# Multi-pass graph attention over edges with node projections and batch statistics

A Trainium2 kernel in raw Bass, and a series of changes to it. Each change is traced through the code, then its result is given.

For each attention pass, `edge_pass` walks `nb` iterations of `RING` = 8 items, held as `QS` = 4 batches of `BATCH` = 2 items with `SLOTS` = 8 edges each. The sync engine loads `meta` and `rec` for a batch, GPSIMD gathers table rows into `got`, VectorE forms logits against a running maximum in `c.M`, and ScalarE takes the exponentials. The weighted rows go to `wrow`, TensorE sums the eight slots of an item into one of two PSUM accumulators by identity matmuls, and VectorE rescales the running sum and adds the accumulator to it. In L3a VectorE weights two heads and ScalarE the other two, and one accumulator `A` is turned into the mean of heads for each tile. Semaphores such as `batch_done`, `taken` and `acc_done` order the engines; those from `c.pass_sems` are shared by all passes, so their thresholds carry an offset of `nb * n_pass`.

## The inputs

The reference program's inputs, by name, type and shape:

~~~text
x: float32 [6250, 128]
src: int32 [106250]
dst: int32 [106250]
edge_attr_128: float32 [106250, 128]
L0_gnn_Wq: float32 [128, 128]
L0_gnn_Wk: float32 [128, 128]
L0_gnn_Wv: float32 [128, 128]
L0_gnn_Wnode: float32 [128, 128]
L0_gnn_Wedge: float32 [8, 128]
L0_gnn_Wgate: float32 [8, 128]
L1_gnn_W: float32 [128, 128]
L1_gnn_att_src: float32 [4, 32]
L1_gnn_att_dst: float32 [4, 32]
L2_gnn_W_src: float32 [128, 128]
L2_gnn_W_dst: float32 [128, 128]
L2_gnn_att: float32 [4, 32]
L2_gnn_bias: float32 [128]
L2_gnn_bn_gamma: float32 [128]
L2_gnn_bn_beta: float32 [128]
L3_gnn_Wq: float32 [64, 128]
L3_gnn_bq: float32 [64]
L3_gnn_Wk: float32 [64, 128]
L3_gnn_bk: float32 [64]
L3_gnn_Wv: float32 [64, 128]
L3_gnn_bv: float32 [64]
~~~

## The kernel

This version passes the check below. Parts that the changes do not touch are left out, as marked.

~~~python
from contextlib import ExitStack
import concourse.bass as bass
from concourse import mybir
F32 = mybir.dt.float32
BF16 = mybir.dt.bfloat16
I32 = mybir.dt.int32
ALU = mybir.AluOpType
ACT = mybir.ActivationFunctionType
X_AXIS = mybir.AxisListType.X
P = 128
N = 6250
E = 106250
F = 128
T = -(-N // P)
NPAD = T * P
LAST = N - (T - 1) * P
GT = 7
NG = T // GT
SLOTS = 8
RING = 8
BATCH = 2
QS = RING // BATCH
BJ = BATCH * SLOTS
BUCKETS = 64
BLK = 250
NBLK = E // BLK
O_W = F + 8
LIST_W = 112
CAP = P * LIST_W
REC = 36
FIRST_AT = BJ
MASK_AT = 20
MASKED = -3.0e38
LOWEST = -1.0e37
# ... lines 35 to 37 left out
ER = 10
E_MAIN = E // P // ER * ER
ESTEPS = E_MAIN // ER
FS = 6
E_TAIL = E - P * E_MAIN
# ... lines 43 to 47 left out
def build(nc, x, src, dst, edge_attr, w, out):
    ctx = ExitStack()
    with ctx:
        c = Core()
        c.nc = nc
        def sb(name, shape, dt=F32, where=ctx):
            return where.enter_context(nc.sbuf_tensor(name, shape, dt))
        def sem(name, where=ctx):
            return where.enter_context(nc.semaphore(name))
# ... lines 57 to 59 left out
        def dram(name, shape, dt=F32):
            return nc.dram_tensor(name, shape, dt).ap()
# ... lines 62 to 112 left out
def constants(c):
    nc = c.nc
    iota_done, made = c.sem("iota_done"), c.sem("const_made")
    with nc.Block() as block:
        @block.gpsimd
        def _(pool):
            nc.gpsimd.iota(c.slot[:], pattern=[[1, SLOTS]], base=0, channel_multiplier=0,
                           allow_small_or_imprecise_dtypes=True)
            nc.gpsimd.iota(c.diag[:], pattern=[[1, P]], base=0, channel_multiplier=-1,
                           allow_small_or_imprecise_dtypes=True).then_inc(iota_done, 1)
        @block.vector
        def _(dve):
            nc.vector.memset(c.ones[:], 1.0)
            nc.vector.memset(c.valid[:], 0.0)
            nc.vector.memset(c.eps[:], 1e-5)
            dve.drain()
            nc.vector.memset(c.valid[0:LAST - LAST % 32, :], 1.0)
            dve.wait_ge(iota_done, 1)
            nc.vector.tensor_scalar(c.ident[:], c.diag[:], 0.0, None, ALU.is_equal)
            dve.drain()
            nc.vector.tensor_reduce(c.valid[96:P, 0:1], c.ident[96:P, 0:LAST], X_AXIS, ALU.add)
            dve.drain()
            nc.vector.tensor_scalar(c.valid[96:P, :], c.ones[96:P, :], c.valid[96:P, 0:1], None,
                                    ALU.mult).then_inc(made, 1)
PE_DEGREES = 18
PE_COUNTS = 20
PE_TALLEST = 36
PE_BEFORE = 43
CHUNKS = 7
WIN_EVERY = 4
def prepare(c):
    nc, w, sem = c.nc, c.w, c.sem
    with ExitStack() as local:
        sb = lambda n, s, d=F32: c.sb(n, s, d, local)
        ps = lambda n, s: local.enter_context(nc.psum_tensor(n, s, F32))
# ... lines 148 to 174 left out
        B, CH = BUCKETS, BUCKETS * T // CHUNKS
# ... lines 176 to 202 left out
        LW = LIST_W
# ... lines 204 to 230 left out
        HI = RING // 2
# ... lines 232 to 239 left out
        with nc.Block() as block:
            @block.sync
            def _(sp):
# ... lines 243 to 245 left out
                sp.dma_start(c.samples_d, c.dst.rearrange("(b r) -> r b", r=BLK)[0:1, :],
                             allow_slow_non_contiguous=True).then_inc(heads_out, 16)
                sp.wait_ge(heads_out, 16)
                sp.dma_start(heads[:], c.samples_d.to_broadcast([P, NBLK])).then_inc(heads_in, 16)
                sp.dma_start(c.src_pad[0:E].rearrange("(a b) -> a b", a=50),
                             c.src.rearrange("(a b) -> a b", a=50)).then_inc(pads, 16)
# ... lines 252 to 261 left out
                def gate_windows(steps, end):
                    for par in range(2):
                        sp.wait_ge(res_out[par], res_count(steps, par))
                    sp.dma_start(c.gate_win[at:end, :], bass.AP(c.edge_gate.tensor, 16 * at, [[16, end - at], [1, 16 * SLOTS]])).then_inc(gwins, 16)
                    return end
                for i in range(2, ESTEPS):
# ... lines 268 to 278 left out
            def _(pe):
                def degrees():
                    pe.wait_ge(mats, 1)
                    nc.tensor.matmul(pn, up1[:], c.start[:], start=True, stop=False)
                    nc.tensor.matmul(pn, up127[:], nxt[:], start=False, stop=True).then_inc(shifted, 1)
                def counts(k):
                    if k == 0:
# ... lines 286 to 289 left out
                    nc.tensor.matmul(pc[0][:, 0:CH], ones_b[:], part, start=True, stop=True)
                    nc.tensor.matmul(pc[1][:, 0:CH], below[:], part, start=True, stop=True).then_inc(counted, 1)
                def tallest():
                    pe.wait_ge(ids_done, 1)
                    nc.tensor.transpose(pt, c.deg[:], c.ident[:]).then_inc(tr, 1)
                    pe.wait_ge(dj_done, 1)
                    nc.tensor.matmul(pj, c.ones[0:T, :], dj[:].rearrange("a b t -> a (b t)"), start=True, stop=True).then_inc(bcast, 1)
                def rows_before():
                    pe.wait_ge(rows_done, 1)
                    nc.tensor.matmul(pcum, before[:], cum[:, LW // RING - 1, :], start=True, stop=True).then_inc(rows_sum, 1)
                beside = {PE_DEGREES: degrees, PE_TALLEST: tallest, PE_BEFORE: rows_before}
                pe.wait_ge(w_in, 48)
                nc.tensor.transpose(pT[0][:, 0, 0:16], w_eg[:], c.ident[0:16, 0:16])
                nc.tensor.transpose(pT[0][:, 1, 0:E_TAIL], tailf[0:E_TAIL, :], c.ident[0:E_TAIL, 0:E_TAIL]).then_inc(w_ready, 1)
                pe.wait_ge(w_t, 1)
                nc.tensor.matmul(pO[0][0:E_TAIL, 0, :], featT[:, 0, 0, 0:E_TAIL], w_egT[:], start=True, stop=True).then_inc(w_ready, 1)
                def project_step(i):
                    pe.wait_ge(tr_copied, 3 * (i + 1))
# ... lines 308 to 361 left out
            def _(pool):
# ... lines 363 to 392 left out
                pool.wait_ge(meta_done, 1)
                pool.dma_start(c.meta_d[0:CAP // BATCH, :].rearrange("(p w) (i c) -> p (w i) c", p=P, i=BATCH), meta[:]).then_inc(meta_out, 16)
                pool.wait_ge(meta_out, 16)
                nb = body_count(c, pool)
# ... lines 397 to 427 left out
            def _(dve):
# ... lines 429 to 481 left out
                v.tensor_tensor(hot[:], cls_io[:].unsqueeze(2).to_broadcast([P, B, T]),
                                cls[:].unsqueeze(1).to_broadcast([P, B, T]), ALU.is_equal).then_inc(hot_done, 1)
                for k in range(CHUNKS):
                    dve.wait_ge(counted, k + 1)
# ... lines 486 to 563 left out
                def offsets(b, h):
# ... lines 565 to 572 left out
                    v.tensor_scalar(off[:, half], offf[:, half], float(E), None, ALU.min).then_inc(off_done, 1)
                def record(b, h, again):
                    if again:
                        dve.wait_ge(rec_out[h], b * 16)
# ... lines 577 to 593 left out
                with dve.Fori(1, nb) as b:
# ... lines 595 to 598 left out
                    record(b, 1, True)
def held(c, eng):
    eng.sem_inc(c.passed, 1)
def body_count(c, eng):
    return eng.value_load(c.bodies[0:1, 0:1], min_val=1, max_val=CAP // RING)
# ... lines 604 to 607 left out
WT_W = KQ3 + F
PROJECTED = {0: (Q0, 3 * F), 1: (W1, F + 8), 2: (SRC2, 2 * F + 8), 3: (KQ3, F)}
TABLE_W = [2 * F, F + 4, F + 4, 64 + F, F + 1]
def load_weights(c):
# ... lines 612 to 620 left out
    with ExitStack() as local:
# ... lines 622 to 625 left out
        pw = local.enter_context(nc.psum_tensor("pw", [P, 8, F], F32))
        with nc.Block() as block:
            @block.sync
            def _(sp):
                for i, name in enumerate(("L0_gnn_Wq", "L0_gnn_Wv", "L0_gnn_Wk", "L0_gnn_Wnode", "L1_gnn_W")):
                    sp.dma_start(raw[:, i, :], w[name]).then_inc(w_in, 16)
                sp.dma_start(raw[0:64, 5, :], w["L3_gnn_Wk"]).then_inc(w_in, 16)
                sp.dma_start(raw[64:P, 5, :], w["L3_gnn_Wq"]).then_inc(w_in, 16)
                sp.dma_start(c.wt[:, SRC2:SRC2 + F], w["L2_gnn_W_src"]).then_inc(w_in, 16)
                sp.dma_start(c.wt[:, DST2:DST2 + F], w["L2_gnn_W_dst"]).then_inc(w_in, 16)
                n = 9
                row = lambda v: v.rearrange("(a b) -> a b", a=1)
                flat = lambda v: row(v.rearrange("h d -> (h d)"))
                for to, of in ((att1[:, 0, :], flat(w["L1_gnn_att_src"])), (att1[:, 1, :], flat(w["L1_gnn_att_dst"])),
                               (c.att2[:], flat(w["L2_gnn_att"])), (c.bias[:], row(w["L2_gnn_bias"])),
                               (c.gamma[:], row(w["L2_gnn_bn_gamma"])), (c.beta[:], row(w["L2_gnn_bn_beta"])),
                               (c.bkq[:, 0:64], row(w["L3_gnn_bk"])), (c.bkq[:, 64:F], row(w["L3_gnn_bq"]))):
                    sp.dma_start(to, of.to_broadcast(list(to.shape))).then_inc(w_in, 16)
                    n += 1
                sp.wait_ge(w_in, 16 * n)
            @block.tensor
            def _(pe):
                pe.wait_ge(w_in, 16 * 17)
                for i in range(6):
                    mm = nc.tensor.transpose(pw[:, i, :], raw[:, i, :], c.ident[:])
                mm.then_inc(turned, 1)
            @block.vector
            def _(dve):
                v = nc.vector
                dve.wait_ge(turned, 1)
                v.tensor_copy(c.wt[:, 0:5 * F].rearrange("p (a f) -> p a f", f=F), pw[:, 0:5, :])
                v.tensor_copy(c.wt[:, KQ3:KQ3 + F], pw[:, 5, :])
                v.tensor_scalar(c.att2_relu[:], c.att2[:], 0.8, None, ALU.mult)
                v.tensor_tensor(tmp[:, 0:2, :], pw[:, 4, :].unsqueeze(1).to_broadcast([P, 2, F]), att1[:], ALU.mult)
                v.tensor_tensor(tmp[:, 2, :], c.wt[:, SRC2:SRC2 + F], c.att2[:], ALU.mult)
                v.tensor_tensor(tmp[:, 3, :], c.wt[:, DST2:DST2 + F], c.att2[:], ALU.mult)
                dve.drain()
                v.tensor_reduce(dots[:].rearrange("p a h -> p (a h)"), tmp[:].rearrange("p a (h d) -> p (a h) d", h=4), X_AXIS, ALU.add)
                dve.drain()
                v.tensor_copy(c.wt[:, W1 + F:W1 + F + 8], dots[:, 0:2, :].rearrange("p a h -> p (a h)"))
                v.tensor_scalar(c.wt[:, SRC2 + F:SRC2 + F + 4], dots[:, 2, :], 0.2, None, ALU.mult)
                v.tensor_scalar(c.wt[:, DST2 + F:DST2 + F + 4], dots[:, 3, :], 0.2, None, ALU.mult)
def project(c, layer):
    nc = c.nc
    last = layer == 5
    R = 0 if last else TABLE_W[layer]
# ... lines 672 to 675 left out
    BANKS, EARLY = 5, 4
    with ExitStack() as local:
        sb = lambda n, s, d=F32: c.sb(tag + n, s, d, local)
        ps = lambda n, s: local.enter_context(nc.psum_tensor(tag + n, s, F32))
# ... lines 680 to 690 left out
        with nc.Block() as block:
            @block.gpsimd
            def _(pool):
                if last:
                    for i in range(T):
                        n = LAST if i == T - 1 else P
                        if i % GT == 0:
                            pool.wait_ge(closed, NG * (layer - 1) + i // GT + 1)
                        pool.indirect_dma_start(out=c.out, out_offset=bass.IndirectOffsetOnAxis(ap=c.ids[0:n, i:i + 1], axis=0),
                                                in_=c.X[0:n, i, :], in_offset=None).then_inc(c.y_out, 16)
                    pool.wait_ge(c.y_out, 16 * T)
                    return
                with pool.Fori(0, NG) as g:
                    G = g + NG * layer
                    nc.gpsimd.tensor_copy(c.id_st[:], c.ids[:, bass.ds(g * GT, GT)])
                    pool.drain()
                    for k in range(GT):
                        pool.wait_ge(rows_done, G * GT + (k + 2))
                        held(c, pool)
                        pool.indirect_dma_start(out=c.tab[layer], out_offset=bass.IndirectOffsetOnAxis(ap=c.id_st[:, k:k + 1], axis=0),
                                                in_=st[:, k, :], in_offset=None).then_inc(scat, 16)
                    pool.wait_ge(scat, (G + 1) * (16 * GT))
                    pool.sem_inc(stage_free, 1)
            if products:
                @block.tensor
                def _(pe):
                    def turn(G, k):
                        if k == 0:
                            pe.wait_ge(staged, G + 1)
                        if k >= 2:
                            pe.wait_ge(copied, G * GT + (k - 1))
                        nc.tensor.transpose(pX[k % 2][:, 0:F], xg[:, k, :], c.ident[:]).then_inc(turned, 1)
                    if first:
                        pe.sem_inc(mm_done, 1)
                    with pe.Fori(0, NG) as g:
                        G = g + NG * layer
                        turn(G, 0)
                        for k in range(GT):
                            if k + 1 < GT:
                                turn(G, k + 1)
                            pe.wait_ge(copied, G * GT + (k + 1))
                            pe.wait_ge(rows_done, G * GT + (1 + max(0, k - BANKS + 1)))
                            nc.tensor.matmul(pW[k % BANKS][:, 0:width], xT[:, k % 2, :], c.wt[:, col:col + width],
                                             start=True, stop=True).then_inc(mm_done, 1)
            if products or closes:
                @block.scalar
                def _(act):
# ... lines 738 to 744 left out
                    def tiles(g, a, b):
                        G = g + NG * layer
# ... lines 747 to 765 left out
            def _(dve):
# ... lines 767 to 771 left out
                def group(a, g):
                    return a[:, bass.ds(g * GT, GT), :]
                def at(a, t, n, n0=0):
                    return a[:, bass.ds(t, 1), n0:n0 + n].rearrange("p a f -> p (a f)")
                def wide(a):
                    return a[:].unsqueeze(2).to_broadcast([P, GT, F])
                def close_sums(g):
                    x = group(c.X, g)
                    if layer == 4:
# ... lines 781 to 785 left out
                        dve.drain()
                        v.tensor_reduce(var[:], tmp[:], X_AXIS, ALU.add).then_inc(summed, 1)
                        return
                    if layer == 2:
# ... lines 790 to 824 left out
                    dve.drain()
                    v.tensor_reduce(var[:], tmp[:], X_AXIS, ALU.add).then_inc(summed, 1)
                def close(g):
                    dve.wait_ge(rooted, g + (NG * (layer - 1) + 1))
# ... lines 829 to 838 left out
                def rows(g):
                    G = g + NG * layer
# ... lines 841 to 844 left out
                    for k in range(GT):
# ... lines 846 to 850 left out
                        W = pW[k % BANKS]
# ... lines 852 to 904 left out
def flat_rows(c):
    return c.O[:, 0:T * F].rearrange("p (t f) -> p t f", f=F)
def node_product(c):
    nc = c.nc
    with ExitStack() as local:
        ps = lambda n, s: local.enter_context(nc.psum_tensor(n, s, F32))
# ... lines 911 to 915 left out
        H, D = 8, F // 8
        with nc.Block() as block:
            @block.vector
            def _(dve):
                v = nc.vector
                o = sums_view(c, H).rearrange("p t (h d) -> p (t h) d", h=H)
                r = c.rs[:].rearrange("p t h -> p (t h)")
                v.tensor_scalar(r, o[:, :, D], 1e-30, None, ALU.max)
                dve.drain()
                v.reciprocal(r, r)
                dve.drain()
                def stage(g):
                    a, b = g * GT * H, (g + 1) * GT * H
                    v.tensor_tensor(og[:, g % 2, :, :].rearrange("p t (h d) -> p (t h) d", h=H), o[:, a:b, 0:D],
                                    r[:, a:b].unsqueeze(2).to_broadcast([P, GT * H, D]), ALU.mult).then_inc(staged, 1)
                def take(g):
                    for h, (a, b) in enumerate(((0, 4), (4, GT))):
                        x = c.X[:, g * GT + a:g * GT + b, :]
                        dve.wait_ge(mm_done, g * GT + b)
                        v.tensor_tensor(x, x, pW[(2 * g + h) % 4][:, 0:b - a, :], ALU.add).then_inc(taken, 1)
                stage(0)
                for g in range(NG):
                    if g + 1 < NG:
                        if g >= 1:
                            dve.wait_ge(turned, g * GT)
                        stage(g + 1)
                    take(g)
            @block.tensor
            def _(pe):
                def turn(n):
                    if n % GT == 0:
                        pe.wait_ge(staged, n // GT + 1)
                    if n >= 2:
                        pe.wait_ge(copied, n - 1)
                    nc.tensor.transpose(pX[n % 2][:, 0:F], og[:, n // GT % 2, n % GT, :], c.ident[:]).then_inc(turned, 1)
                turn(0)
                for n in range(T):
                    if n + 1 < T:
                        turn(n + 1)
                    pe.wait_ge(copied, n + 1)
                    half = 2 * (n // GT) + (n % GT >= 4)
                    if half >= 4:
                        pe.wait_ge(taken, half - 3)
                    nc.tensor.matmul(pW[half % 4][:, n % GT % 4, :], oT[:, n % 2, :], c.wt[:, NODE0:NODE0 + F],
                                     start=True, stop=True).then_inc(mm_done, 1)
            @block.scalar
            def _(act):
                for n in range(T):
                    act.wait_ge(turned, n + 1)
                    if n >= 2:
                        act.wait_ge(mm_done, n - 1)
                    nc.scalar.copy(oT[:, n % 2, :], pX[n % 2][:, 0:F]).then_inc(copied, 1)
def batch_statistics(c):
    nc = c.nc
    full = [P, T, F]
    with ExitStack() as local:
        mean = c.sb("mean", [P, F], F32, local)
        sd = c.sb("sd", [P, F], F32, local)
        pm = local.enter_context(nc.psum_tensor("pm", [P, F], F32))
        pv = local.enter_context(nc.psum_tensor("pv", [P, F], F32))
# ... lines 976 to 978 left out
        with nc.Block() as block:
            @block.vector
            def _(dve):
                v = nc.vector
                H, D = 4, F // 4
                o = sums_view(c, H).rearrange("p t (h d) -> p (t h) d", h=H)
                r = c.rs[:].rearrange("p t h -> p (t h)")[:, 0:T * H]
                v.tensor_scalar(r, o[:, :, D], 1e-30, None, ALU.max)
                dve.drain()
                v.reciprocal(r, r)
                dve.drain()
                for a, b in zip(cuts, cuts[1:]):
                    k = c.K[:, a:b, :]
                    v.tensor_tensor(k.rearrange("p t (h d) -> p (t h) d", h=H), o[:, a * H:b * H, 0:D],
                                    r[:, a * H:b * H].unsqueeze(2).to_broadcast([P, (b - a) * H, D]), ALU.mult)
                    dve.drain()
                    v.tensor_tensor(k, k, over_tiles(c.bias[:], [P, b - a, F]), ALU.add).then_inc(rows_done, 1)
                dve.wait_ge(summed, 1)
                v.tensor_scalar(mean[:], pm[:], 1.0 / N, None, ALU.mult)
                dve.drain()
                for a, b in zip(cuts, cuts[1:]):
                    v.tensor_tensor(c.K[:, a:b, :], c.K[:, a:b, :], over_tiles(mean[:], [P, b - a, F]), ALU.subtract).then_inc(centred, 1)
                dve.wait_ge(rooted, 1)
                v.reciprocal(sd[:], sd[:])
                dve.drain()
                v.tensor_tensor(c.gamma[:], sd[:], c.gamma[:], ALU.mult)
            @block.tensor
            def _(pe):
                def sum_nodes(to, rows, ready, done):
                    for n, (a, b) in enumerate(zip(cuts, cuts[1:])):
                        pe.wait_ge(ready, n + 1)
                        for t in range(a, b):
                            mm = nc.tensor.matmul(to[:], (c.valid if t == T - 1 else c.ones)[:], rows[:, t, :],
                                                  start=t == 0, stop=t == T - 1)
                    mm.then_inc(done, 1)
                sum_nodes(pm, c.K, rows_done, summed)
                sum_nodes(pv, flat_rows(c), squared, var_sum)
            @block.scalar
            def _(act):
                sq = flat_rows(c)
                for n, (a, b) in enumerate(zip(cuts, cuts[1:])):
                    act.wait_ge(centred, n + 1)
                    nc.scalar.activation(sq[:, a:b, :], c.K[:, a:b, :], ACT.Square).then_inc(squared, 1)
                act.wait_ge(var_sum, 1)
                nc.scalar.activation(sd[:], pv[:], ACT.Sqrt, bias=c.eps[:], scale=1.0 / N).then_inc(rooted, 1)
HEADS = {"L0": 8, "L1": 4, "L2": 4, "L3a": 4, "L3c": 1}
TABLE = {"L0": 0, "L1": 1, "L2": 2, "L3a": 3, "L3c": 4}
PASSES = ["L0", "L1", "L2", "L3a", "L3c"]
def sums_view(c, H, more=0):
    w = F + H + more
    return c.O[:, 0:T * w].rearrange("p (t w) -> p t w", w=w)
def edge_pass(c, kind):
    nc = c.nc
    H, tab = HEADS[kind], c.tab[TABLE[kind]]
    R = TABLE_W[TABLE[kind]]
    D = F // H
    tag = kind + "_"
    grand = kind == "L3a"
    rows_at = 64 if grand else F if kind == "L0" else 0
    W = 4 * F if grand else F + H + (kind == "L3c")
    C = 5 if kind == "L3c" else H
    with ExitStack() as local:
        sb = lambda n, s, d=F32: c.sb(tag + n, s, d, local)
        meta = sb("meta", [1, QS, BATCH * 4], I32)
        rec = sb("rec", [P, QS, REC], I32)
        got = sb("got", [P, QS, BJ, R])
        gate = sb("gate", [P, QS, BJ, 16]) if kind == "L0" else None
        raw = sb("raw", [P, QS, BJ, 4]) if kind in ("L3a", "L3c") else None
        prod = sb("prod", [P, BJ, 64 if grand else F]) if kind in ("L0", "L2", "L3a") else None
        wrow = sb("wrow", [P, BATCH, SLOTS, W])
        lg = sb("lg", [P, QS, BJ + BATCH, C])
        ex = sb("ex", [P, QS, BJ + BATCH, C])
        wt = sb("w", [P, BJ, max(H, 4)])
        watt = sb("watt", [P, BJ])
# ... lines 1053 to 1055 left out
        A = sb("A", [P, W]) if grand else None
        collapse = sb("col", [P, W]) if grand else None
        rS = sb("rS", [P, H])
        acc = [local.enter_context(nc.psum_tensor(tag + f"acc{i}", [P, 512], F32)) for i in range(BATCH)]
        got_in = [c.sem(tag + f"got{q}") for q in range(QS)]
        raw_out = [c.sem(tag + f"ro{q}") for q in range(QS)] if kind == "L3a" else None
        raw_in = [c.sem(tag + f"ri{q}") for q in range(QS)] if kind == "L3c" else None
        raw_done = c.sem(tag + "rd") if kind == "L3a" else None
        z_done, relu_done = (c.sem(tag + "z"), c.sem(tag + "relu")) if kind == "L2" else (None, None)
        rec_in, batch_done, lg_done, ex_done, w_done, acc_done, taken = c.pass_sems
        n_pass = PASSES.index(kind)
        maskf = rec[:].bitcast(F32)
        O = flat_rows(c) if grand else sums_view(c, H, 1 if kind == "L3c" else 0)
        last_meta = sb("last_meta", [1, 2, BATCH * 4], I32)
        on_act = 2 if grand else 0
        act_w_done = c.sem(tag + "aw") if grand else None
        m0 = 4 if kind == "L3c" else 0
        with nc.Block() as block:
            @block.vector
            def _(dve):
                v = nc.vector
                v.memset(got[:], 0.0)
                v.memset(lg[:], 0.0)
                v.memset(wrow[:], 0.0)
                if kind not in ("L1", "L2"):
                    v.memset(c.O[:], 0.0)
                    v.memset(c.M[:, :, m0:m0 + H], LOWEST)
                if grand:
                    v.memset(c.S[:], 0.0)
                    v.memset(A[:], 0.0)
        with nc.Block() as block:
            @block.sync
            def _(sp):
                nb = body_count(c, sp)
                with sp.Fori(0, nb) as b:
                    for q in range(QS):
                        s = b * QS + q
                        sp.wait_ge(batch_done, (b + nb * n_pass) * QS + (q + 1))
                        if grand:
                            held(c, sp)
                            sp.wait_ge(act_w_done, b * RING + (q + 1) * BATCH)
                        sp.dma_start(meta[:, q, :], c.meta_d[bass.ds(s, 1), :]).then_inc(rec_in[q], 16)
                        sp.dma_start(rec[:, q, :], c.rec_d[bass.ds(s, 1), :, :].rearrange("o p c -> (o p) c")).then_inc(rec_in[q], 16)
                        if kind == "L3c":
                            sp.dma_start(raw[:, q, :, :].rearrange("p j h -> p (j h)"),
                                         c.logit_d[bass.ds(s, 1), :, :].rearrange("o p c -> (o p) c")).then_inc(raw_in[q], 16)
            @block.gpsimd
            def _(pool):
                nb = body_count(c, pool)
                with pool.Fori(0, nb) as b:
                    for q in range(QS):
                        pool.wait_ge(rec_in[q], (b + nb * n_pass) * 32 + 32)
                        held(c, pool)
                        for i in range(BATCH):
                            used = pool.value_load(meta[0:1, q, 4 * i + 1:4 * i + 2], min_val=0, max_val=SLOTS)
                            if kind == "L0":
                                pool.indirect_dma_start(out=gate[:, q, i * SLOTS:(i + 1) * SLOTS, :].rearrange("p j h -> p (j h)"),
                                                        out_offset=None, in_=c.gate_win,
                                                        in_offset=bass.IndirectOffsetOnAxis(ap=rec[:, q, FIRST_AT + i:FIRST_AT + i + 1], axis=0)
                                                        ).then_inc(got_in[q], 16)
                            for j in range(i * SLOTS, (i + 1) * SLOTS):
                                with pool.If(used > j - i * SLOTS):
                                    pool.indirect_dma_start(out=got[:, q, j, :], out_offset=None, in_=tab,
                                                            in_offset=bass.IndirectOffsetOnAxis(ap=rec[:, q, j:j + 1], axis=0)).then_inc(got_in[q], 16)
            @block.scalar
            def _(act):
                nb = body_count(c, act)
                if kind == "L3a":
                    act.sem_inc(act_w_done, RING)
                    for q in range(QS):
                        act.sem_inc(raw_out[q], 16)
                with act.Fori(0, nb) as b:
                    for q in range(QS):
                        if kind == "L2":
                            act.wait_ge(z_done, b * QS + (q + 1))
                            nc.scalar.activation(prod[:], prod[:], ACT.Relu).then_inc(relu_done, 1)
                        if kind == "L3a":
                            act.wait_ge(raw_done, b * QS + (q + 1))
                            act.dma_start(c.logit_d[bass.ds(b * QS + q, 1), :, :].rearrange("o p c -> (o p) c"),
                                          raw[:, q, :, :].rearrange("p j h -> p (j h)")).then_inc(raw_out[q], 16)
                        act.wait_ge(lg_done, (b + nb * n_pass) * QS + (q + 1))
                        nc.scalar.activation(ex[:, q, :, :], lg[:, q, :, :], ACT.Exp).then_inc(ex_done, 1)
                        if grand:
                            act.wait_ge(ex_done, (b + nb * n_pass) * QS + (q + 1))
                            for i in range(BATCH):
                                act.wait_ge(taken, (b + nb * n_pass) * RING + (i + 1 + q * BATCH))
                                held(c, act)
                                for j in range(SLOTS):
                                    for h in range(H - on_act, H):
                                        at_j = i * SLOTS + j
                                        done = nc.scalar.mul(wrow[:, i, j, h * F:(h + 1) * F], got[:, q, at_j, rows_at:rows_at + F],
                                                             ex[:, q, at_j, h:h + 1])
                                done.then_inc(act_w_done, 1)
                if kind == "L3a":
                    for q in range(QS):
                        act.wait_ge(raw_out[q], nb * 16 + 16)
                    held(c, act)
            @block.tensor
            def _(pe):
                if n_pass == 0:
                    pe.sem_inc(acc_done, RING)
                nb = body_count(c, pe)
                with pe.Fori(0, nb) as b:
                    for u in range(RING):
                        pe.wait_ge(taken, (b + nb * n_pass) * RING + (u + 1))
                        pe.wait_ge(w_done, (b + nb * n_pass) * RING + (u + 1))
                        if grand:
                            pe.wait_ge(act_w_done, b * RING + (RING + u + 1))
                        for j in range(SLOTS):
                            mm = nc.tensor.matmul(acc[u % BATCH][:, 0:W], c.ident[:], wrow[:, u % BATCH, j, :],
                                                  start=(j == 0), stop=(j == SLOTS - 1))
                        mm.then_inc(acc_done, 1)
            @block.vector
            def _(dve):
                v = nc.vector
                if n_pass == 0:
                    dve.sem_inc(batch_done, QS)
                    dve.sem_inc(taken, BATCH)
                nb = body_count(c, dve)
                tiles = {}
                def at(a, q, i, n, n0=0):
                    return a[:, bass.ds(tiles[q][i], 1), n0:n0 + n].rearrange("p a f -> p (a f)")
                def over(ap, n=SLOTS):
                    return ap.unsqueeze(1).to_broadcast([ap.shape[0], n, ap.shape[1]])
                def item(i):
                    return slice(i * SLOTS, (i + 1) * SLOTS)
                def arrive(b, q):
                    dve.wait_ge(rec_in[q], (b + nb * n_pass) * 32 + 32)
                    if kind == "L3c":
                        dve.wait_ge(raw_in[q], b * 16 + 16)
                    if kind == "L3a":
                        dve.wait_ge(raw_out[q], b * 16 + 16)
                    held(c, dve)
                    tiles[q] = [dve.value_load(meta[0:1, q, 4 * i:4 * i + 1], min_val=0, max_val=T - 1) for i in range(BATCH)]
                    gathers = dve.value_load(meta[0:1, q, 3:4], min_val=1, max_val=CAP * SLOTS)
                    dve.wait_ge(got_in[q], (gathers + (b + 1) * BATCH) * 16 if kind == "L0" else gathers * 16)
                def logits(b, q):
                    l = lg[:, q, 0:BJ, m0:m0 + H]
                    mask = maskf[:, q, MASK_AT:MASK_AT + BJ]
                    wide = mask.unsqueeze(2).to_broadcast([P, BJ, H])
                    G = got[:, q, :, :]
                    if kind == "L0":
                        for i in range(BATCH):
                            v.tensor_tensor(prod[:, item(i), :], G[:, item(i), 0:F], over(at(c.K, q, i, F)), ALU.mult)
                        dve.drain()
                        v.tensor_reduce(l, prod[:].rearrange("p j (h d) -> p j h d", h=H), X_AXIS, ALU.add)
                        dve.drain()
                        v.tensor_scalar(l, l, 5.0, -5.0, ALU.min, ALU.max)
# ... lines 1204 to 1233 left out
                    else:
                        for i in range(BATCH):
                            v.tensor_tensor(lg[:, q, item(i), 0:4], raw[:, q, item(i), :], over(at(c.M, q, i, 4)), ALU.subtract)
                            v.scalar_tensor_tensor(lg[:, q, item(i), 4], G[:, item(i), F], c.g[:, bass.ds(tiles[q][i], 1)],
                                                   mask[:, item(i)], ALU.add, ALU.add)
                    dve.drain()
                    v.tensor_reduce(mx[:], l.rearrange("p (i j) h -> p i h j", i=BATCH), X_AXIS, ALU.max)
                    dve.drain()
                    for i in range(BATCH):
                        M = at(c.M, q, i, H, m0)
# ... lines 1244 to 1248 left out
                        dve.drain()
                    to = lg[:, q, 0:BJ, m0:m0 + H].rearrange("p (i j) h -> p i j h", i=BATCH)
                    v.tensor_tensor(to, l.rearrange("p (i j) h -> p i j h", i=BATCH),
                                    mnew[:].unsqueeze(2).to_broadcast([P, BATCH, SLOTS, H]), ALU.subtract).then_inc(lg_done, 1)
                def weights(b, q):
                    dve.wait_ge(ex_done, (b + nb * n_pass) * QS + (q + 1))
                    held(c, dve)
                    e = ex[:, q, 0:BJ, m0:m0 + H]
                    if kind == "L0":
                        v.tensor_tensor(wt[:], e, gate[:, q, :, 8:16], ALU.mult)
                        dve.drain()
                    if kind == "L3c":
                        for i in range(BATCH):
                            v.tensor_tensor(wt[:, item(i), :], ex[:, q, item(i), 0:4], over(at(c.rs, q, i, 4)), ALU.mult)
                        dve.drain()
                        v.tensor_reduce(watt[:], wt[:], X_AXIS, ALU.add)
                        dve.drain()
                        v.tensor_tensor(watt[:], watt[:], ex[:, q, 0:BJ, 4], ALU.mult)
                        dve.drain()
                    if grand:
                        v.tensor_reduce(psum_s[:], e.rearrange("p (i j) h -> p i h j", i=BATCH), X_AXIS, ALU.add)
                def weigh(b, q, i):
                    x = got[:, q, item(i), rows_at:rows_at + F]
                    to = wrow[:, i, :, :]
                    ei = ex[:, q, item(i), m0:m0 + H]
                    if grand:
                        n = H - on_act
                        v.tensor_tensor(to[:, :, 0:n * F].rearrange("p j (h f) -> p j h f", h=n), x.unsqueeze(2).to_broadcast([P, SLOTS, n, F]),
                                        ei[:, :, 0:n].unsqueeze(3).to_broadcast([P, SLOTS, n, F]), ALU.mult).then_inc(w_done, 1)
                        s = at(c.S, q, i, H)
                        v.tensor_tensor(s, s, ex[:, q, BJ + i, :], ALU.mult)
                        dve.drain()
                        v.tensor_tensor(s, s, psum_s[:, i, :], ALU.add)
                        dve.drain()
                    elif kind == "L3c":
                        v.tensor_copy(to[:, :, F], ex[:, q, item(i), 4])
                        v.tensor_copy(to[:, :, F + 1], watt[:, item(i)])
                        v.tensor_tensor(to[:, :, 0:F], x, watt[:, item(i)].unsqueeze(2).to_broadcast([P, SLOTS, F]),
                                        ALU.mult).then_inc(w_done, 1)
                    else:
                        parts = to.rearrange("p j (h d) -> p j h d", h=H)
                        a = wt[:, item(i), :] if kind == "L0" else ei
                        v.tensor_copy(parts[:, :, :, D], ei)
                        v.tensor_tensor(parts[:, :, :, 0:D], x.rearrange("p j (h d) -> p j h d", h=H),
                                        a.unsqueeze(3).to_broadcast([P, SLOTS, H, D]), ALU.mult).then_inc(w_done, 1)
                def release():
                    dve.drain().then_inc(batch_done, 1)
                def add_up(b, q, i, after=None):
                    corr = ex[:, q, BJ + i, m0:m0 + H]
                    if grand:
                        o, n = A[:].rearrange("p (h d) -> p h d", h=H), F
                        v.tensor_scalar(rS[:], at(c.S, q, i, H), 1e-16, float(H), ALU.add, ALU.mult)
                    elif kind == "L3c":
                        o, n = at(O, q, i, W).unsqueeze(1), W
                    else:
                        o, n = at(O, q, i, W).rearrange("p (h d) -> p h d", h=H), D + 1
                    v.tensor_tensor(o, o, corr.unsqueeze(2).to_broadcast([P, H, n]), ALU.mult)
                    dve.drain()
                    if grand:
                        v.reciprocal(rS[:], rS[:])
                    dve.wait_ge(acc_done, (b + nb * n_pass) * RING + (RING + q * BATCH + i + 1))
                    v.tensor_tensor(o, o, acc[i][:, 0:W].rearrange("p (h d) -> p h d", h=H), ALU.add).then_inc(taken, 1)
                    dve.drain()
                    if grand and after is None:
                        mean_of_heads(q, i)
                    elif grand:
                        with dve.If(tiles[q][i] < after):
                            mean_of_heads(q, i)
                def mean_of_heads(q, i):
                    v.tensor_tensor(collapse[:].rearrange("p (h f) -> p h f", h=H), A[:].rearrange("p (h d) -> p h d", h=H),
                                    rS[:].unsqueeze(2).to_broadcast([P, H, F]), ALU.mult)
                    v.tensor_copy(at(c.rs, q, i, H), rS[:])
                    dve.drain()
                    v.tensor_reduce(at(O, q, i, F), collapse[:].rearrange("p (h f) -> p f h", h=H), X_AXIS, ALU.add)
                    dve.drain()
                def add_rows(b, q):
                    for i in range(BATCH):
                        last = v.tensor_tensor(prod[:, item(i), :], got[:, q, item(i), 0:F], over(at(c.K, q, i, F)), ALU.add)
                    last.then_inc(z_done, 1)
                def finish(b, q, again=True):
                    weights(b, q)
                    weigh(b, q, 0)
                    if q >= 1:
                        add_up(b, q - 1, 1, tiles[q][0])
                    elif again:
                        add_up(b - 1, QS - 1, 1, tiles[0][0])
                    weigh(b, q, 1)
                    release()
                def old_tiles():
                    for n in range(2):
                        tiles[QS - 2 + n] = [dve.value_load(last_meta[0:1, n, 4 * i:4 * i + 1], min_val=0, max_val=T - 1) for i in range(BATCH)]
                def body(b, again):
                    for q in range(QS):
                        arrive(b, q)
                        if q >= QS - 2:
                            v.tensor_copy(last_meta[:, q - QS + 2, :], meta[:, q, :])
                        if kind == "L2":
                            add_rows(b, q)
                        if q >= 1:
                            finish(b, q - 1, again)
                            logits(b, q)
                            add_up(b, q - 1, 0, tiles[q - 1][1])
                        else:
                            if again:
                                held(c, dve)
                                old_tiles()
                                finish(b - 1, QS - 1)
                            logits(b, q)
                            if again:
                                add_up(b - 1, QS - 1, 0, tiles[QS - 1][1])
                body(0, False)
                with dve.Fori(1, nb) as b:
                    body(b, True)
                old_tiles()
                finish(nb - 1, QS - 1)
                add_up(nb - 1, QS - 1, 0)
                add_up(nb - 1, QS - 1, 1)
_INS = ("x", "src", "dst", "edge_attr_128")
def kernel(**inputs):
    import numpy as np
    import concourse.bacc as bacc
    from concourse.bass_utils import run_bass_kernel_spmd
    nc = bacc.Bacc("TRN2", target_bir_lowering=False, num_devices=1)
    arrays, aps = {}, {}
    for name in inputs:
        a = np.ascontiguousarray(inputs[name])
        arrays["in_" + name] = a
        aps[name] = nc.dram_tensor("in_" + name, a.shape, mybir.dt.from_np(a.dtype), kind="ExternalInput").ap()
    out = nc.dram_tensor("out_x", (N, F), F32, kind="ExternalOutput").ap()
# ... lines 1378 to 1381 left out
~~~

## The check

Each version is built for the chip and then run in the instruction-level simulator with its race detector on. The run must end, and the outputs must be finite and agree with the reference within bounds. A version can fail by a data race (a PSUM bank conflict among them), a semaphore race, a deadlock, NaN or inf, wrong values, a read of memory that it has not written, or a refusal by the build. The simulator fills memory that was never written with NaN and refuses most reads of bytes that still belong to an earlier tile.

## Change 1, to the kernel above

~~~diff
--- before.py
+++ after.py
@@ -1325,44 +1325,29 @@
                     for i in range(BATCH):
                         last = v.tensor_tensor(prod[:, item(i), :], got[:, q, item(i), 0:F], over(at(c.K, q, i, F)), ALU.add)
                     last.then_inc(z_done, 1)
-                def finish(b, q, again=True):
+                def finish(b, q):
                     weights(b, q)
                     weigh(b, q, 0)
                     if q >= 1:
-                        add_up(b, q - 1, 1, tiles[q][0])
-                    elif again:
-                        add_up(b - 1, QS - 1, 1, tiles[0][0])
+                        add_up(b, q - 1, 1)
                     weigh(b, q, 1)
                     release()
-                def old_tiles():
-                    for n in range(2):
-                        tiles[QS - 2 + n] = [dve.value_load(last_meta[0:1, n, 4 * i:4 * i + 1], min_val=0, max_val=T - 1) for i in range(BATCH)]
-                def body(b, again):
+                with dve.Fori(0, nb) as b:
                     for q in range(QS):
                         arrive(b, q)
-                        if q >= QS - 2:
-                            v.tensor_copy(last_meta[:, q - QS + 2, :], meta[:, q, :])
                         if kind == "L2":
                             add_rows(b, q)
+                        if kind != "L2" and q == 0:
+                            logits(b, q)
                         if q >= 1:
-                            finish(b, q - 1, again)
+                            finish(b, q - 1)
+                        if kind == "L2" or q >= 1:
                             logits(b, q)
-                            add_up(b, q - 1, 0, tiles[q - 1][1])
-                        else:
-                            if again:
-                                held(c, dve)
-                                old_tiles()
-                                finish(b - 1, QS - 1)
-                            logits(b, q)
-                            if again:
-                                add_up(b - 1, QS - 1, 0, tiles[QS - 1][1])
-                body(0, False)
-                with dve.Fori(1, nb) as b:
-                    body(b, True)
-                old_tiles()
-                finish(nb - 1, QS - 1)
-                add_up(nb - 1, QS - 1, 0)
-                add_up(nb - 1, QS - 1, 1)
+                        if q >= 1:
+                            add_up(b, q - 1, 0)
+                    finish(b, QS - 1)
+                    add_up(b, QS - 1, 0)
+                    add_up(b, QS - 1, 1)
 _INS = ("x", "src", "dst", "edge_attr_128")
 def kernel(**inputs):
     import numpy as np
~~~

The vector loop of edge_pass runs from 0 to nb and completes its last batch inside the same iteration, so last_meta, old_tiles and the tile comparison passed to add_up fall out of use. Two things are to be checked: whether the waits on batch_done, taken and acc_done can all be met in the new order, and whether mean_of_heads, run for every item, leaves each tile's final O and c.rs correct.

`batch_done` starts at `QS` = 4, so its wait before loading batch (b, q) needs the release of batch q one iteration earlier; in L3a the wait on `act_w_done`, which starts at `RING` = 8, needs ScalarE's products of that same earlier batch. Each iteration now calls `finish` for q = 0 to 3 and makes its four releases itself. `taken` starts at 2, so item u's matmuls, and ScalarE's L3a products, need the takes of items 0 to u − 2. The `add_up` calls still run in the order u = 0 to 7: item 5 is taken inside `finish(b, QS - 1)` before `weigh(b, q, 1)` prepares item 7, and items 6 and 7 follow. Each `acc_done` wait stands after its own item's `weigh`, and ScalarE issues `ACT.Exp` before products that wait on `taken`. Every wait can be met.

`A` is one accumulator for all tiles, and the kernel above, but for its last two items, writes a mean only where `tiles[q][i] < after`, so items already arrive in rising tile order. An extra `mean_of_heads` writes only its own tile's `O` and `c.rs`, which that tile's next item overwrites. At a tile's last item, `A` and `c.S` hold complete sums, and the closing `dve.drain()` precedes any reuse of `collapse`.

Verdict: it passes the check.

Result: the version passed the check.

## Change 2, on top of change 1

~~~diff
--- before.py
+++ after.py
@@ -1091,9 +1091,6 @@
                     for q in range(QS):
                         s = b * QS + q
                         sp.wait_ge(batch_done, (b + nb * n_pass) * QS + (q + 1))
-                        if grand:
-                            held(c, sp)
-                            sp.wait_ge(act_w_done, b * RING + (q + 1) * BATCH)
                         sp.dma_start(meta[:, q, :], c.meta_d[bass.ds(s, 1), :]).then_inc(rec_in[q], 16)
                         sp.dma_start(rec[:, q, :], c.rec_d[bass.ds(s, 1), :, :].rearrange("o p c -> (o p) c")).then_inc(rec_in[q], 16)
                         if kind == "L3c":
@@ -1121,7 +1118,6 @@
             def _(act):
                 nb = body_count(c, act)
                 if kind == "L3a":
-                    act.sem_inc(act_w_done, RING)
                     for q in range(QS):
                         act.sem_inc(raw_out[q], 16)
                 with act.Fori(0, nb) as b:
@@ -1135,32 +1131,17 @@
                                           raw[:, q, :, :].rearrange("p j h -> p (j h)")).then_inc(raw_out[q], 16)
                         act.wait_ge(lg_done, (b + nb * n_pass) * QS + (q + 1))
                         nc.scalar.activation(ex[:, q, :, :], lg[:, q, :, :], ACT.Exp).then_inc(ex_done, 1)
-                        if grand:
-                            act.wait_ge(ex_done, (b + nb * n_pass) * QS + (q + 1))
-                            for i in range(BATCH):
-                                act.wait_ge(taken, (b + nb * n_pass) * RING + (i + 1 + q * BATCH))
-                                held(c, act)
-                                for j in range(SLOTS):
-                                    for h in range(H - on_act, H):
-                                        at_j = i * SLOTS + j
-                                        done = nc.scalar.mul(wrow[:, i, j, h * F:(h + 1) * F], got[:, q, at_j, rows_at:rows_at + F],
-                                                             ex[:, q, at_j, h:h + 1])
-                                done.then_inc(act_w_done, 1)
                 if kind == "L3a":
                     for q in range(QS):
                         act.wait_ge(raw_out[q], nb * 16 + 16)
                     held(c, act)
             @block.tensor
             def _(pe):
-                if n_pass == 0:
-                    pe.sem_inc(acc_done, RING)
                 nb = body_count(c, pe)
                 with pe.Fori(0, nb) as b:
                     for u in range(RING):
                         pe.wait_ge(taken, (b + nb * n_pass) * RING + (u + 1))
                         pe.wait_ge(w_done, (b + nb * n_pass) * RING + (u + 1))
-                        if grand:
-                            pe.wait_ge(act_w_done, b * RING + (RING + u + 1))
                         for j in range(SLOTS):
                             mm = nc.tensor.matmul(acc[u % BATCH][:, 0:W], c.ident[:], wrow[:, u % BATCH, j, :],
                                                   start=(j == 0), stop=(j == SLOTS - 1))
@@ -1272,9 +1253,8 @@
                     to = wrow[:, i, :, :]
                     ei = ex[:, q, item(i), m0:m0 + H]
                     if grand:
-                        n = H - on_act
-                        v.tensor_tensor(to[:, :, 0:n * F].rearrange("p j (h f) -> p j h f", h=n), x.unsqueeze(2).to_broadcast([P, SLOTS, n, F]),
-                                        ei[:, :, 0:n].unsqueeze(3).to_broadcast([P, SLOTS, n, F]), ALU.mult).then_inc(w_done, 1)
+                        v.tensor_tensor(to.rearrange("p j (h f) -> p j h f", h=H), x.unsqueeze(2).to_broadcast([P, SLOTS, H, F]),
+                                        ei.unsqueeze(3).to_broadcast([P, SLOTS, H, F]), ALU.mult).then_inc(w_done, 1)
                         s = at(c.S, q, i, H)
                         v.tensor_tensor(s, s, ex[:, q, BJ + i, :], ALU.mult)
                         dve.drain()
@@ -1293,7 +1273,7 @@
                                         a.unsqueeze(3).to_broadcast([P, SLOTS, H, D]), ALU.mult).then_inc(w_done, 1)
                 def release():
                     dve.drain().then_inc(batch_done, 1)
-                def add_up(b, q, i, after=None):
+                def add_up(b, q, i):
                     corr = ex[:, q, BJ + i, m0:m0 + H]
                     if grand:
                         o, n = A[:].rearrange("p (h d) -> p h d", h=H), F
@@ -1306,21 +1286,14 @@
                     dve.drain()
                     if grand:
                         v.reciprocal(rS[:], rS[:])
-                    dve.wait_ge(acc_done, (b + nb * n_pass) * RING + (RING + q * BATCH + i + 1))
+                    dve.wait_ge(acc_done, (b + nb * n_pass) * RING + (q * BATCH + i + 1))
                     v.tensor_tensor(o, o, acc[i][:, 0:W].rearrange("p (h d) -> p h d", h=H), ALU.add).then_inc(taken, 1)
                     dve.drain()
-                    if grand and after is None:
-                        mean_of_heads(q, i)
-                    elif grand:
-                        with dve.If(tiles[q][i] < after):
-                            mean_of_heads(q, i)
-                def mean_of_heads(q, i):
-                    v.tensor_tensor(collapse[:].rearrange("p (h f) -> p h f", h=H), A[:].rearrange("p (h d) -> p h d", h=H),
-                                    rS[:].unsqueeze(2).to_broadcast([P, H, F]), ALU.mult)
-                    v.tensor_copy(at(c.rs, q, i, H), rS[:])
-                    dve.drain()
-                    v.tensor_reduce(at(O, q, i, F), collapse[:].rearrange("p (h f) -> p f h", h=H), X_AXIS, ALU.add)
-                    dve.drain()
+                    if grand:
+                        v.tensor_tensor(collapse[:].rearrange("p (h f) -> p h f", h=H), o, rS[:].unsqueeze(2).to_broadcast([P, H, F]), ALU.mult)
+                        v.tensor_copy(at(c.rs, q, i, H), rS[:])
+                        dve.drain()
+                        v.tensor_reduce(at(O, q, i, F), collapse[:].rearrange("p (h f) -> p f h", h=H), X_AXIS, ALU.add)
                 def add_rows(b, q):
                     for i in range(BATCH):
                         last = v.tensor_tensor(prod[:, item(i), :], got[:, q, item(i), 0:F], over(at(c.K, q, i, F)), ALU.add)
~~~

For L3a, VectorE now weights all four heads, act_w_done goes unused, acc_done loses its initial RING along with the matching offset, and the head mean moves into add_up without its final drain. Two things are to be checked: whether add_up's acc_done wait passes only after its own item's matmuls in every pass, and whether accesses to collapse, rS and O stay ordered around the last tensor_reduce.

`acc_done` now starts at 0 and gains one per item, on the last of eight matmuls, so a pass adds nb * 8. `add_up` waits for `(b + nb * n_pass) * RING + (q * BATCH + i + 1)`: every count of earlier passes and iterations, then those up to its own item. The Trainium skill's TensorE page says matmuls complete in program order, so that count covers this item's last matmul. The count can arrive, because one product raising `w_done` now fills all `H` = 4 heads, the 512 columns the matmul reads. The next matmul into `acc[i]` waits on `taken`, raised by the add that reads it.

The readers of `rS` and `A` stand before the drain that precedes the last `tensor_reduce`. The next `add_up` writes `rS`, scales `A` and drains, so that reduce has finished before `collapse` or `O` is written again. After the final item comes the end of the block, the same boundary that in later passes alone orders `v.memset(got[:], 0.0)` before the gathers. ScalarE no longer reads `got`, so the release on `batch_done` is enough for its reload. The accesses stay ordered.

Verdict: it passes the check.

Result: the version passed the check.

## Change 3, to the kernel above

~~~diff
--- before.py
+++ after.py
@@ -1121,7 +1121,6 @@
             def _(act):
                 nb = body_count(c, act)
                 if kind == "L3a":
-                    act.sem_inc(act_w_done, RING)
                     for q in range(QS):
                         act.sem_inc(raw_out[q], 16)
                 with act.Fori(0, nb) as b:
~~~

The change removes the initial increment of act_w_done by RING that ScalarE makes before its loop in the L3a pass. Two things are to be checked: whether the sync engine's wait on act_w_done can be met in the first iteration before any batch is loaded, and whether the tensor engine's threshold b * RING + (RING + u + 1) matches the ScalarE products of item u in that same iteration.

L3a is pass 3, so `batch_done` stands at 12 * nb + 4 and its first wait, for 12 * nb + 1, passes. Next, `sp.wait_ge(act_w_done, b * RING + (q + 1) * BATCH)` asks for 2 at b = 0, q = 0, ahead of both DMAs that raise `rec_in[0]`. `act_w_done` is new in this pass and holds 0; its one remaining increment is `done.then_inc(act_w_done, 1)`, after ScalarE's products. ScalarE first waits for `raw_done` to reach 1. No program but VectorE's raises it, and VectorE's first wait, in `arrive(b, q)`, needs 32 more on `rec_in[0]`. Sync waits for ScalarE, ScalarE for VectorE, VectorE for sync: the circle closes with no batch loaded.

ScalarE's products of item u bring the count to b * 8 + u + 1, while the tensor engine's threshold is 8 higher, the count of the same item one iteration later. That is a second fault, but it is never reached: the tensor engine stops earlier, on `w_done`, which needs VectorE's `weigh`. The pass deadlocks.

Verdict: it deadlocks.

Result: the version deadlocked.

~~~text
DeadlockException: Deadlock detected!
simulate(): machine quiescent with 5 timeline(s) still parked — deadlock:
  Core 0: ACT waits for DVE, DVE waits for SP, SP waits for ACT.
  The program has branches, so an instruction said to be still to come may never run.
  Core 0: ACT is stuck at I-19087 (FusedRegOps, just before kernel.py:1133): L3a_rd (Sem211) is 0 and must be >= 1. DVE I-14628 (Drain, just before kernel.py:1239) would add 1, but comes 19 instructions after I-14579, where DVE is stuck; 7 more instructions would add to it.
  Core 0: DVE is stuck at I-14579 (EventSemaphore, just before kernel.py:1188): rec0 (Sem101) is 1536 and must be >= 1568. SP I-13542 (DMACopy, kernel.py:1097) would add 16, but comes 1 instruction after I-19067, where SP is stuck; 3 more instructions would add to it.
[cut]
~~~
